# A change to a kernel

A Trainium2 kernel in raw Bass. Each change is traced through the code before it is run; then its result is given, and at the end why.

## The inputs

From the reference program:

~~~python
kernel_name = 'mk_hybrid_d2_jaxref_r8_c7c349'
~~~

The reference program's inputs, by name, type and shape:

~~~text
L0_attn_a_x: float32 [2, 1024, 256]
L0_attn_a_lora_start_indices: int32 [4]
L0_attn_a_Wq: float32 [256, 256]
L0_attn_a_Aq: float32 [4, 16, 256]
L0_attn_a_Bq: float32 [4, 256, 16]
L0_attn_a_Wk: float32 [256, 256]
L0_attn_a_Ak: float32 [4, 16, 256]
L0_attn_a_Bk: float32 [4, 256, 16]
L0_attn_a_Wv: float32 [256, 256]
L0_attn_a_Av: float32 [4, 16, 256]
L0_attn_a_Bv: float32 [4, 256, 16]
L0_attn_a_Wo: float32 [256, 256]
L0_attn_a_Ao: float32 [4, 16, 256]
L0_attn_a_Bo: float32 [4, 256, 16]
L0_attn_b_Wq: float32 [256, 256]
L0_attn_b_Wk: float32 [256, 256]
L0_attn_b_Wv: float32 [256, 256]
L0_attn_b_Wf: float32 [32, 256]
L0_attn_b_bf: float32 [32]
L0_attn_b_Wo: float32 [256, 256]
L0_ffn_lut: float32 [16]
L0_ffn_gate_idx: int32 [688, 256]
L0_ffn_up_idx: int32 [688, 256]
L0_ffn_down_idx: int32 [256, 688]
L1_attn_a_W_qkv: float32 [256, 768]
L1_attn_a_b_qkv: float32 [768]
L1_attn_a_W_out: float32 [256, 256]
L1_attn_a_b_out: float32 [256]
L1_attn_b_gamma: float32 [256]
L1_attn_b_beta: float32 [256]
L1_attn_b_W_in: float32 [256, 384]
L1_attn_b_b_in: float32 [384]
L1_attn_b_W_out: float32 [128, 256]
L1_attn_b_b_out: float32 [256]
L1_attn_b_W_skip: float32 [256, 256]
L1_attn_b_b_skip: float32 [256]
L1_ffn_W_fc: float32 [1024, 256]
L1_ffn_W_proj: float32 [256, 1024]
~~~

## The kernel

This version passes the check below. Parts that the changes do not touch are left out, as marked.

~~~python
from contextlib import ExitStack
import numpy as np
import concourse.bass as bass
from concourse import mybir
F32 = mybir.dt.float32
BF16 = mybir.dt.bfloat16
I32 = mybir.dt.int32
ACT = mybir.ActivationFunctionType
ALU = mybir.AluOpType
AX = mybir.AxisListType.X
P = 128
BATCH, SEQ, DIM = 2, 1024, 256
TILES = SEQ // P
KD = DIM // P
CHUNK = 512
CHUNKS = SEQ // CHUNK
# ... lines 17 to 20 left out
INTER = 688
# ... lines 22 to 25 left out
SCAN = 128
GH = 4
SLOTS = 4
# ... lines 29 to 31 left out
MROW = 96
NEG = -1e30
ONE_PAIR = float(np.array(0x3F803F80, np.uint32).view(np.float32))
class Phase:
    def __init__(self, nc, old):
        self.nc, self.old, self.ctx, self.mine = nc, old, ExitStack(), []
    def sem(self, name):
        s = self.ctx.enter_context(self.nc.semaphore(name))
        self.mine.append(s)
        return s
# ... lines 42 to 54 left out
def build(nc, io, out, upto=99):
    old = []
    with ExitStack() as ctx:
# ... lines 58 to 74 left out
        probs = sb("probs", [P, 4, 2, CHUNK])
# ... lines 76 to 82 left out
        aug_q = arena_q[:].bitcast(BF16).rearrange("p (s h t) -> p s h t", s=SLOTS, h=GH)
# ... lines 84 to 107 left out
        idb = sb("idb", [P, P], BF16)
        masks = sb("masks", [P, 2 * P], BF16)
        mask_q = masks[:, 0:P]
        mask_k = masks[:, P:2 * P]
# ... lines 112 to 116 left out
        ps = ctx.enter_context(nc.psum_tensor("ps", [P, 8, CHUNK], F32))
        def psb(bank, rows, cols):
            return ps[0:rows, bank, :].bitcast(BF16)[:, 0:cols]
        parts_d = nc.dram_tensor("parts_scratch", [2, KD, 3, P, SEQ], BF16, kind="Internal").ap()
        cparts_d = nc.dram_tensor("gates_scratch", [3, 32, SEQ], BF16, kind="Internal").ap()
        def prologue():
            with Phase(nc, old) as ph:
                ld_small, ld_w, ld_idx, ld_fc = [ph.sem(n) for n in ("ld_small", "ld_w", "ld_idx", "ld_fc")]
                idx_clear, picked, summed, pooled = [ph.sem(n) for n in ("idx_clear", "picked", "summed", "pooled")]
                id_ready = ph.sem("id_ready")
                absd, tern, tern_done, tr_ready, tr_free = [ph.sem(n) for n in ("absd", "tern", "tern_done", "tr_ready", "tr_free")]
# ... lines 128 to 131 left out
                pick = probs[:].rearrange("p a b c -> p (a b c)")
# ... lines 133 to 194 left out
                def _(dve):
# ... lines 196 to 211 left out
                    for m in range(2):
# ... lines 213 to 217 left out
                        steps = [
                            lambda: dve.tensor_reduce(s_sum, wabs.rearrange("p (g e) -> p g e", e=GROUP), AX, ALU.add),
# ... lines 220 to 236 left out
                def _(act):
                    act.wait_ge(ld_fc, 64)
                    act.activation(idb[:], idf[:], ACT.Copy).then_inc(id_ready, 1)
# ... lines 240 to 261 left out
                def _(pe):
                    pe.wait_ge(id_ready, 1)
                    for m in range(2):
                        pe.wait_ge(tern_done, m + 1)
                        for j in range(4):
# ... lines 267 to 269 left out
                            for k in range(KD):
                                for i in range(2):
# ... lines 272 to 277 left out
                                    t = pe.transpose(psb(q % 2, P, 1024)[:, at:at + P], src, idb[:])
                            t.then_inc(tr_ready, 1)
        def row_tiles(name, kind, w=None, bias=(), norms=1, store=False, row=None, fill_keys=None):
            with Phase(nc, old) as ph:
                sem = lambda s: ph.sem(f"{name}_{s}")
                x_in = [sem(f"x_in{t}") for t in range(TILES)] if kind == "load" else None
                turned_in, attnT_ready, po_ready, x_new = sem("turned_in"), sem("attnT_ready"), sem("po_ready"), sem("x_new")
                chain, pt_ready, pt_free, biased, stored = sem("chain"), sem("pt_ready"), sem("pt_free"), sem("biased"), sem("stored")
                var_ready, sd_ready, n_ready = ([sem(f"{s}{j}") for j in range(2)] for s in ("var_ready", "sd_ready", "n_ready"))
                filled = sem("filled")
                lora_ld, base_ld, lora_masked, delta_ready, w_ready = (sem(s) for s in ("lora_ld", "base_ld", "lora_masked", "delta_ready", "w_ready"))
# ... lines 289 to 293 left out
                def _(sp):
                    ph.clear_old(sp)
                    if kind == "load":
# ... lines 297 to 325 left out
                def _(pe):
# ... lines 327 to 332 left out
                    def project(t):
# ... lines 334 to 346 left out
                        for i, (lhsT, rhs) in enumerate(parts):
                            mm = pe.matmul(po, lhsT, rhs, start=(i == 0), stop=(i == len(parts) - 1))
                        mm.then_inc(po_ready, 1)
# ... lines 350 to 361 left out
                    for t in range(TILES + lag):
                        if kind == "attn" and t + 1 < TILES:
                            bring(t + 1)
                        if kind != "load" and t < TILES:
# ... lines 366 to 368 left out
                    if kind == "load":
                        pe.wait_ge(lora_masked, 4)
                        for a in range(4):
                            if a:
                                pe.wait_ge(w_ready, a)
                            for k in range(KD):
                                mm = pe.matmul(ps[:, 6, k * DIM:(k + 1) * DIM], la[:, a, k * P:(k + 1) * P], lb[:, a, :],
                                               start=True, stop=True)
                            mm.then_inc(delta_ready, 1)
                @block.vector
                def _(dve):
                    n_chain = [0]
                    def settle(ins):
                        n_chain[0] += 1
                        ins.then_inc(chain, 1)
                        dve.wait_ge(chain, n_chain[0])
                    def residual(t):
                        if kind == "load":
# ... lines 387 to 423 left out
                    if kind == "load":
                        dve.wait_ge(lora_ld, 32)
                        settle(dve.tensor_scalar(pick_row[:, 0:4], starts[:], row_no[:, 0:1], None, ALU.is_le))
                        settle(dve.tensor_reduce(pick_row[:, 4:5], pick_row[:, 0:4], AX, ALU.add))
# ... lines 428 to 469 left out
        def lut_hidden(name):
            with Phase(nc, old) as ph:
                gu_ready, silu_ready, h_ready = (ph.sem(f"{name}_{s}") for s in ("gu_ready", "silu_ready", "h_ready"))
                block = ph.block()
                jobs = [(i, c) for c in range(CHUNKS) for i in range(IT)]
                bank = lambda n: 2 * (n % 4)
# ... lines 476 to 479 left out
                def _(pe):
                    for n, (i, c) in enumerate(jobs):
# ... lines 482 to 484 left out
                        for g in range(2):
                            for k in range(KD):
                                mm = pe.matmul(ps[0:r, bank(n) + g, :], wgu[:, k, g * INTER + i * P:g * INTER + i * P + r],
                                               xnT[:, k, tok], start=(k == 0), stop=(k == KD - 1))
                        mm.then_inc(gu_ready, 1)
                @block.scalar
                def _(act):
                    for n, (i, c) in enumerate(jobs):
# ... lines 493 to 496 left out
                        act.activation(probs[0:r, n % 4, 0, :], ps[0:r, bank(n), :], ACT.Silu).then_inc(silu_ready, 1)
                @block.vector
                def _(dve):
                    for n, (i, c) in enumerate(jobs):
                        r, tok = min(P, INTER - i * P), slice(c * CHUNK, (c + 1) * CHUNK)
                        dve.wait_ge(silu_ready, n + 1)
                        dve.tensor_tensor(hT[0:r, i, tok], ps[0:r, bank(n) + 1, :], probs[0:r, n % 4, 0, :],
                                          ALU.mult).then_inc(h_ready, 1)
        def tern_hidden(name):
            with Phase(nc, old) as ph:
                f_ready, relu_ready, h_ready, sq_ready, ms_ready, chain, root_ready = (
                    ph.sem(f"{name}_{s}") for s in ("f_ready", "relu_ready", "h_ready", "sq_ready", "ms_ready", "chain", "root_ready"))
# ... lines 509 to 514 left out
                def _(pe):
                    def sums(c):
                        pe.wait_ge(sq_ready, HT * (c + 1))
                        for t in range(c * TILES // CHUNKS, (c + 1) * TILES // CHUNKS):
                            for m in range(HT):
                                mm = pe.matmul(ps[:, 7, t:t + 1], hsq[:, m, t * P:(t + 1) * P], onesf[:, 0:1],
                                               start=(m == 0), stop=(m == HT - 1))
                        mm.then_inc(ms_ready, 1)
                    for n, (m, c) in enumerate(jobs):
                        if n >= 4:
                            pe.wait_ge(h_ready, n - 3)
                        for k in range(KD):
                            mm = pe.matmul(ps[:, n % 4, :], w1T[:, k, m * P:(m + 1) * P], xnT[:, k, c * CHUNK:(c + 1) * CHUNK],
                                           start=(k == 0), stop=(k == KD - 1))
                        mm.then_inc(f_ready, 1)
# ... lines 530 to 537 left out
                def _(act):
                    for n, (m, c) in enumerate(jobs):
                        act.wait_ge(f_ready, n + 1)
                        if n >= 4:
                            act.wait_ge(h_ready, n - 3)
                        act.activation(probs[:, n % 4, 0, :], ps[:, n % 4, :], ACT.Relu).then_inc(relu_ready, 1)
                        if n:
                            square(act, n - 1)
                    square(act, len(jobs) - 1)
                    act.wait_ge(chain, 1)
                    act.activation(rms[:, 1, :], rms[:, 0, :], ACT.Sqrt).then_inc(root_ready, 1)
                @block.vector
                def _(dve):
                    for n, (m, c) in enumerate(jobs):
                        dve.wait_ge(relu_ready, n + 1)
                        dve.scalar_tensor_tensor(out=hT[:, m, c * CHUNK:(c + 1) * CHUNK], in0=ps[:, n % 4, :], scalar=0.0,
                                                 in1=probs[:, n % 4, 0, :], op0=ALU.max, op1=ALU.mult).then_inc(h_ready, 1)
                    dve.wait_ge(ms_ready, CHUNKS)
                    dve.tensor_scalar(rms[:, 0, :], ps[:, 7, 0:TILES], 1.0 / HIDDEN, float(np.finfo(np.float32).eps),
                                      ALU.mult, ALU.add).then_inc(chain, 1)
                    dve.wait_ge(root_ready, 1)
                    dve.reciprocal(rms[:, 2, :], rms[:, 1, :]).then_inc(chain, 1)
        def scan():
            with Phase(nc, old) as ph:
                g_ready, gate_done, one_minus, ab_ready, h_ready, y_ready = (
                    ph.sem(f"scan_{s}") for s in ("g_ready", "gate_done", "one_minus", "ab_ready", "h_ready", "y_ready"))
                block = ph.block()
                alpha, tc = probs[:, 0].rearrange("p a b -> p (a b)"), probs[:, 1].rearrange("p a b -> p (a b)")
                oma, ab = probs[:, 2].rearrange("p a b -> p (a b)"), probs[:, 3].rearrange("p a b -> p (a b)")
                hs = arena_k[:, 3072:3072 + SEQ]
                order = (0, 1, 2)
                @block.sync
                def _(sp):
                    ph.clear_old(sp)
                @block.tensor
                def _(pe):
                    for c in range(CHUNKS):
                        for e in order:
                            for k in range(KD):
                                mm = pe.matmul(ps[:, 3 * c + e, :], win[:, k, e * SCAN:(e + 1) * SCAN],
                                               uT[:, k, c * CHUNK:(c + 1) * CHUNK], start=(k == 0), stop=(k == KD - 1))
                            mm.then_inc(g_ready, 1)
                @block.scalar
                def _(act):
                    for c in range(CHUNKS):
                        tok = slice(c * CHUNK, (c + 1) * CHUNK)
                        act.wait_ge(g_ready, 3 * c + 1)
                        act.activation(alpha[:, tok], ps[:, 3 * c, :], ACT.Sigmoid, bias=bin_[:, 0:1]).then_inc(gate_done, 1)
                        act.wait_ge(g_ready, 3 * c + 3)
                        act.activation(tc[:, tok], ps[:, 3 * c + 2, :], ACT.Tanh, bias=bin_[:, 2:3]).then_inc(gate_done, 1)
                @block.vector
                def _(dve):
                    for c in range(CHUNKS):
                        tok = slice(c * CHUNK, (c + 1) * CHUNK)
                        dve.wait_ge(gate_done, 2 * c + 1)
                        dve.tensor_scalar(oma[:, tok], alpha[:, tok], -1.0, 1.0, ALU.mult, ALU.add).then_inc(one_minus, 1)
                        dve.wait_ge(g_ready, 3 * c + 2)
                        dve.scalar_tensor_tensor(out=ab[:, tok], in0=ps[:, 3 * c + 1, :], scalar=bin_[:, 1:2], in1=alpha[:, tok],
                                                 op0=ALU.add, op1=ALU.mult).then_inc(ab_ready, 1)
                        dve.wait_ge(one_minus, c + 1)
                        dve.wait_ge(ab_ready, c + 1)
                        dve.tensor_tensor_scan(hs[:, tok], oma[:, tok], ab[:, tok],
                                               hs[:, c * CHUNK - 1:c * CHUNK] if c else 0.0, ALU.mult, ALU.add).then_inc(h_ready, 1)
                        dve.wait_ge(gate_done, 2 * c + 2)
                        dve.wait_ge(h_ready, c + 1)
                        dve.tensor_tensor(yT[:, tok], hs[:, tok], tc[:, tok], ALU.mult).then_inc(y_ready, 1)
        PASS1 = []
        for half in range(2):
            for t in range(4 * half, TILES):
                n = min(P * (t + 1) - CHUNK * half, CHUNK)
                per = CHUNK // n if CHUNK // n != 3 else 2
                for h0 in range(0, GH, per):
                    PASS1.append((half, n, h0, per, t, t // 4 == half))
        PASS2 = [(c, j) for c in range(CHUNKS) for j in range(4 * (c + 1))]
        AHEAD = 0.2
        width = [(c + 1) * CHUNK - max(c * CHUNK, j * P) for c, j in PASS2]
        ends = [(sum(width[:k]) + width[k] * (i + 1) / 4) / sum(width) for k in range(len(PASS2)) for i in range(4)]
        DEAL = [[[] for _ in range(4)] for _ in PASS2]
        EARLY = 0
        for b in range(len(PASS1)):
            due = (b + 1) / len(PASS1) - AHEAD
            ahead = 1 if due > 0 else 2
            EARLY += ahead == 2
            at = min(i for i, e in enumerate(ends) if e > due + ahead - 1 - 1e-9)
            DEAL[at // 4][at % 4].append((ahead, b))
        LAST_MAX = max(k for k in range(len(PASS2)) for p in DEAL[k] if (1, len(PASS1) - 1) in p)
        TURN_MAX = LAST_MAX + 1
        JOBS = [(a, dt, c) for dt in range(KD) for c in range(CHUNKS) for a in range(2)]
        FIRST = len(JOBS) // KD
        done = lambda n: [("rot", n), ("rem1", n), ("rem2", n)]
        ORDER = [("qk", 0)]
        for n in range(1, 6):
            ORDER += [("qk", n)] + done(n - 1) + [("v", t) for t in (2 * n - 8, 2 * n - 7) if t >= 0]
        rest = [("qk", 6)] + done(5) + [("v", 4), ("qk", 7)] + done(6) + [("v", 5)] + done(7) + [("v", 6), ("v", 7)]
        for b in range(len(PASS1)):
            ORDER.append(("max", b))
            if b % 2 == 1 and rest:
                ORDER.append(rest.pop(0))
        ORDER += rest
        def attention(name, d, w, scale=1.0, q_scale=None, rope=False, bias=False, gates=False):
            heads = DIM // d
            groups = heads // GH
            in_tile = P // d
            M = d + 1
            rows1 = MROW
            rows2 = MROW + 3
            with Phase(nc, old) as ph:
                sem = lambda s: ph.sem(f"{name}_{s}")
                (p_ready, f_ready, r_ready, cos_ready, roped, src_ready, cast1, rem1, cast2, rem2, v_ready, v_kept,
                 z_ready, ones, gact, gdve, gstored) = (
                    sem(s) for s in ("p_ready", "f_ready", "r_ready", "cos_ready", "rope", "src_ready", "cast1", "rem1", "cast2",
                                     "rem2", "v_ready", "v_kept", "z_ready", "ones", "gact", "gdve", "gstored"))
                stored = [sem("stored_even"), sem("stored_odd")]
                loaded = [sem(f"loaded{s}") for s in range(SLOTS)]
                placed = [sem(f"placed{s}") for s in range(2)]
                filled, p1_ready, p1_max, mp_ready, turned, misc_free, mT_ready = (
                    sem(s) for s in ("filled", "p1_ready", "p1_max", "mp_ready", "turned", "misc_free", "mT_ready"))
                p2_ready, exp_done, pv_done, u_ready, normed, chain, clean = (
                    sem(s) for s in ("p2_ready", "exp_done", "pv_done", "u_ready", "normed", "chain", "clean"))
                block = ph.block()
                vh = v_aug[:, :, 0:heads * M].rearrange("p t (h e) -> p t h e", e=M)
                n_load = 2 * len(RUNS) + (1 if gates else 0)
                QK, ROT, V, ACC, MISC = 2, 4, 6, 6, 7
                two = lambda a: a.rearrange("p (b n) -> p b n", b=2)
                stage, stage_t = probs[:].rearrange("p a b n -> p (a b n)"), attn_tok[:].rearrange("p t n -> p (t n)")
                f, fcos, fsin, fsrc = (two(stage[:, i * 1024:(i + 1) * 1024]) for i in range(4))
                if not rope:
                    fsrc = f
                rem = u_sb
                pt = stage_t[:, 0:1536].bitcast(BF16).rearrange("p (b r n) -> p b r n", b=2, r=3)
                g_log, g_min, g_cum = (stage[0:32, i * SEQ:(i + 1) * SEQ] for i in (1, 2, 3))
                g_rem = g_log
                last = 2 * SEQ * (SLOTS - 1)
                g_pt = arena_k[0:32, last:last + 1536].bitcast(BF16).rearrange("p (r n) -> p r n", r=3)
                @block.sync
                def _(sp):
                    ph.clear_old(sp)
                    def store(n):
                        a, dt, c = JOBS[n]
                        sp.wait_ge(cast1, n + 1)
                        sp.wait_ge(cast2, n + 1)
                        sp.wait_ge(rem2, n + 1)
                        sp.dma_start(parts_d[a, dt, :, :, c * CHUNK:(c + 1) * CHUNK].rearrange("r p n -> p r n"),
                                     pt[:, n % 2]).then_inc(stored[n % 2], 16)
                    def load(g):
                        s, dt, h0 = g % SLOTS, g * GH // in_tile, g * GH % in_tile
                        if g >= SLOTS:
                            sp.wait_ge(p2_ready, 2 * len(PASS2) * (g - SLOTS + 1))
                        src = lambda side: parts_d[side, dt].rearrange("r (e h) t -> r e h t", h=in_tile)[:, :, h0:h0 + GH, :]
                        for part, (r, n) in enumerate(RUNS):
                            sp.dma_start(aug_q[r * d:(r + n) * d, s, :, :],
                                         src(0)[part].unsqueeze(0).to_broadcast([n, d, GH, SEQ])).then_inc(loaded[s], 16)
                            sp.dma_start(aug_k[r * d:(r + n) * d, s, :, :],
                                         src(1)[0:n].rearrange("r e h t -> (r e) h t")).then_inc(loaded[s], 16)
                        if gates:
                            if g == 0:
                                sp.wait_ge(gdve, 7)
                                sp.dma_start(cparts_d.rearrange("r p n -> p r n"), g_pt).then_inc(gstored, 16)
                                sp.wait_ge(gstored, 16)
                            sp.dma_start(aug_k[NP * d:NP * d + 3, s, :, :], cparts_d[:, g * GH:(g + 1) * GH, :]).then_inc(loaded[s], 16)
                    def place(g):
                        sp.wait_ge(mT_ready, g + 1)
                        sp.dma_start(aug_q[MROW:MROW + 3, g % SLOTS, :, :], mT[0:96, g % 2, :]).then_inc(placed[g % 2], 16)
                    for n in range(FIRST):
                        store(n)
                    for b in range(2):
                        sp.wait_ge(stored[b], 16 * FIRST // 2)
                    if gates:
                        sp.wait_ge(filled, 1)
                    for g in range(2):
                        load(g)
                    for n in range(FIRST, len(JOBS)):
                        store(n)
                    for b in range(2):
                        sp.wait_ge(stored[b], 16 * len(JOBS) // 2)
                    for g in range(2, SLOTS):
                        load(g)
                    place(0)
                    for g in range(groups):
                        if g + 1 < groups:
                            place(g + 1)
                        if g + SLOTS < groups:
                            load(g + SLOTS)
                @block.gpsimd
                def _(pool):
                    pool.memset(vh[:, :, :, 0:1], 1.0).then_inc(ones, 1)
                    if gates:
                        pool.wait_ge(ones, 1)
                        pool.memset(arena_q[0:MROW], ONE_PAIR).then_inc(filled, 1)
                    if rope:
                        for n, (a, dt, c) in enumerate(JOBS):
                            pool.wait_ge(f_ready, n + 1)
                            if n >= 2:
                                pool.wait_ge(src_ready, n - 1)
                            pool.tensor_tensor(fcos[:, n % 2], f[:, n % 2], cs[:, 0, c * CHUNK:(c + 1) * CHUNK],
                                               ALU.mult).then_inc(cos_ready, 1)
                @block.tensor
                def _(pe):
                    n1, n2, n_misc = [0], [0], [0]
                    def pass1(g, b):
                        half, n, h0, per, t, masked = PASS1[b]
                        i = n1[0]
                        n1[0] += 1
                        s = g % SLOTS
                        if b == 0:
                            pe.wait_ge(loaded[s], 16 * n_load * (g // SLOTS + 1))
                        if i >= 2:
                            pe.wait_ge(p1_max, i - 1)
                        bank = ps[:, i % 2, 0:per * n].rearrange("p (h n) -> p h n", h=per)
                        for h in range(per):
                            mm = pe.matmul(bank[:, h, :], aug_q[0:rows1, s, h0 + h, t * P:(t + 1) * P],
                                           aug_k[0:rows1, s, h0 + h, half * CHUNK:half * CHUNK + n],
                                           start=(h == 0), stop=(h == per - 1 and not masked), skip_group_check=True)
                        if masked:
                            mm = pe.matmul(bank[:, :, n - P:n], idb[:], mask_q.unsqueeze(1).to_broadcast([P, per, P]),
                                           start=False, stop=True, skip_group_check=True)
                        mm.then_inc(p1_ready, 1)
                    def pass2(g, k, pair):
                        c, j = PASS2[k]
                        s, q0 = g % SLOTS, max(c * CHUNK, j * P)
                        N = (c + 1) * CHUNK - q0
                        if k == 0 and pair == 0:
                            pe.wait_ge(placed[g % 2], 16 * (g // 2 + 1))
                        i = n2[0]
                        n2[0] += 1
                        if i >= 2:
                            pe.wait_ge(exp_done, i - 1)
                        for a in range(2):
                            h, bank = 2 * pair + a, 2 + 2 * (i % 2) + a
                            mm = pe.matmul(ps[:, bank, 0:N], aug_k[0:rows2, s, h, j * P:(j + 1) * P],
                                           aug_q[0:rows2, s, h, q0:q0 + N], start=True, stop=(j < 4 * c))
                            if j >= 4 * c:
                                mm = pe.matmul(ps[:, bank, 0:P], idb[:], mask_k, start=False, stop=True)
                        mm.then_inc(p2_ready, 1)
                    def values(g, k, pair):
                        c, j = PASS2[k]
                        q0 = max(c * CHUNK, j * P)
                        N = (c + 1) * CHUNK - q0
                        step = g * len(PASS2) + k
                        chunk = 2 * g + c
                        pe.wait_ge(exp_done, 2 * step + pair + 1)
                        if j == 0 and pair == 0 and chunk >= 1:
                            pe.wait_ge(u_ready, chunk)
                        if step == 0:
                            pe.wait_ge(clean, 1)
                        for h in (2 * pair, 2 * pair + 1):
                            i = 2 * step + pair
                            mm = pe.matmul(ps[32 * h:32 * h + M, ACC, q0 - c * CHUNK:CHUNK], vh[:, j, g * GH + h, :],
                                           probs[:, i % 4, h % 2, 0:N], start=(j == 0), stop=(j == 4 * c + 3))
                        mm.then_inc(pv_done, 1)
                    def turn_out(g, c):
                        pe.wait_ge(u_ready, 2 * g + c + 1)
                        if n_misc[0]:
                            pe.wait_ge(misc_free, n_misc[0])
                        n_misc[0] += 1
                        for t in range(4):
                            tr = pe.transpose(ps[:, MISC, t * P:(t + 1) * P], u_sb[:, c, t * P:(t + 1) * P], idf[:])
                        tr.then_inc(turned, 1)
                    def turn_max(g):
                        pe.wait_ge(mp_ready, g + 1)
                        if g == 0:
                            pe.wait_ge(v_kept, TILES)
                        if n_misc[0]:
                            pe.wait_ge(misc_free, n_misc[0])
                        n_misc[0] += 1
                        pe.transpose(psb(MISC, 96, P), mparts[:].rearrange("p r h t -> p (r h t)"), idb[:]).then_inc(turned, 1)
                    def gate_scores():
                        for c in range(CHUNKS):
                            for k in range(KD):
                                mm = pe.matmul(ps[0:32, V + c, :], wf[:, k, :], xnT[:, k, c * CHUNK:(c + 1) * CHUNK],
                                               start=(k == 0), stop=(k == KD - 1))
                            mm.then_inc(z_ready, 1)
                    def project(n):
                        a, dt, c = JOBS[n]
                        if n >= 2:
                            pe.wait_ge(f_ready, n - 1)
                        for k in range(KD):
                            mm = pe.matmul(ps[:, QK + n % 2, :], w[:, a, k, dt * P:(dt + 1) * P], xnT[:, k, c * CHUNK:(c + 1) * CHUNK],
                                           start=(k == 0), stop=(k == KD - 1))
                        mm.then_inc(p_ready, 1)
                    def rotate(n):
                        pe.wait_ge(f_ready, n + 1)
                        if n >= 2:
                            pe.wait_ge(roped, n - 1)
                        pe.matmul(ps[:, ROT + n % 2, :], rot[:], f[:, n % 2], start=True, stop=True).then_inc(r_ready, 1)
                    def token_values(t):
                        if gates and t == 0:
                            pe.wait_ge(gact, 1)
                            pe.wait_ge(gdve, 1)
                        if t >= 2:
                            pe.wait_ge(v_kept, t - 1)
                        for k in range(KD):
                            mm = pe.matmul(ps[:, V + t % 2, 0:DIM], xnT[:, k, t * P:(t + 1) * P], w[:, 2, k, :],
                                           start=(k == 0), stop=(k == KD - 1))
                        mm.then_inc(v_ready, 1)
                    for what, n in ORDER:
                        if what == "qk":
                            project(n)
                            if n == 1 and gates:
                                gate_scores()
                        elif what == "rot" and rope:
                            rotate(n)
                        elif what == "v":
                            token_values(n)
                        elif what == "max":
                            pass1(0, n)
                    turn_max(0)
                    pe.wait_ge(f_ready, len(JOBS))
                    if rope:
                        pe.wait_ge(roped, len(JOBS))
                    for b in range(EARLY):
                        pass1(1, b)
                    for g in range(groups):
                        for k in range(len(PASS2)):
                            before = (g, k - 1) if k else (g - 1, len(PASS2) - 1)
                            for place in range(4):
                                if place < 2:
                                    pass2(g, k, place)
                                elif before[0] >= 0:
                                    values(*before, place - 2)
                                for ahead, b in DEAL[k][place]:
                                    if g + ahead < groups:
                                        pass1(g + ahead, b)
                            if k == 5:
                                turn_out(g, 0)
                            if k == 1 and g:
                                turn_out(g - 1, 1)
                            if k == TURN_MAX and g + 1 < groups:
                                turn_max(g + 1)
                    for pair in range(2):
                        values(groups - 1, len(PASS2) - 1, pair)
                    turn_out(groups - 1, 1)
                @block.scalar
                def _(act):
                    n2 = [0]
                    def project(n):
                        a, dt, c = JOBS[n]
                        act.wait_ge(p_ready, n + 1)
                        if n >= 2:
                            act.wait_ge(rem1, n - 1)
                            if rope:
                                act.wait_ge(r_ready, n - 1)
                                act.wait_ge(cos_ready, n - 1)
                        kw = {"bias": bqk[:, a, dt:dt + 1]} if bias else {}
                        if a == 0 and q_scale is not None:
                            kw["scale"] = q_scale
                        act.activation(f[:, n % 2], ps[:, QK + n % 2, :], ACT.Identity, **kw).then_inc(f_ready, 1)
                    def cast_hi(n):
                        act.wait_ge(src_ready if rope else f_ready, n + 1)
                        if n >= 2:
                            act.wait_ge(stored[n % 2], 16 * (n // 2))
                        act.activation(pt[:, n % 2, 0], fsrc[:, n % 2], ACT.Copy).then_inc(cast1, 1)
                    def cast_mid(n):
                        act.wait_ge(rem1, n + 1)
                        act.activation(pt[:, n % 2, 1], rem[:, n % 2], ACT.Copy).then_inc(cast2, 1)
                    def keep_values(t):
                        if t == 0:
                            act.wait_ge(ones, 1)
                        act.wait_ge(v_ready, t + 1)
                        act.activation(vh[:, t, :, 1:], ps[:, V + t % 2, 0:DIM].rearrange("p (h e) -> p h e", e=d),
                                       ACT.Copy).then_inc(v_kept, 1)
                    def gate_logs():
                        zb = ps[0:32, V:V + 2, :].rearrange("p a b -> p (a b)")
                        act.wait_ge(z_ready, CHUNKS)
                        act.activation(g_log, zb, ACT.Abs, bias=bf[:]).then_inc(gact, 1)
                        act.wait_ge(gact, 1)
                        act.activation(g_log, g_log, ACT.Exp, scale=-1.0).then_inc(gact, 1)
                        act.wait_ge(gact, 2)
                        act.activation(g_log, g_log, ACT.Ln, bias=1.0).then_inc(gact, 1)
                    for what, n in ORDER:
                        if what == "qk":
                            project(n)
                        elif what == "rot":
                            cast_hi(n)
                        elif what == "rem1":
                            cast_mid(n)
                            if n == 0 and gates:
                                gate_logs()
                        elif what == "v" and not bias:
                            keep_values(n)
                    act.wait_ge(rem2, len(JOBS))
                    if gates:
                        act.wait_ge(gdve, 7)
                    def keep(g, c):
                        act.wait_ge(pv_done, 2 * (g * len(PASS2) + 4 * (1 + 2 * c)))
                        if 2 * g + c >= 2:
                            act.wait_ge(normed, 2 * g + c - 1)
                        act.activation(u_sb[:, c, :], ps[:, ACC, :], ACT.Copy).then_inc(u_ready, 1)
                    for g in range(groups):
                        for k, (c, j) in enumerate(PASS2):
                            N = (c + 1) * CHUNK - max(c * CHUNK, j * P)
                            for pair in range(2):
                                i = n2[0]
                                n2[0] += 1
                                act.wait_ge(p2_ready, i + 1)
                                if i >= 4:
                                    act.wait_ge(pv_done, i - 3)
                                b = 2 + 2 * (i % 2)
                                act.activation(probs[:, i % 4, :, 0:N], ps[:, b:b + 2, 0:N], ACT.Exp, scale=scale).then_inc(exp_done, 1)
                            if k == 4:
                                keep(g, 0)
                            if k == 0 and g:
                                keep(g - 1, 1)
                    keep(groups - 1, 1)
                @block.vector
                def _(dve):
                    n1, n_chain, n_turned = [0], [0], [0]
                    def settle(ins):
                        n_chain[0] += 1
                        ins.then_inc(chain, 1)
                        dve.wait_ge(chain, n_chain[0])
                    def maxima(g, b):
                        half, n, h0, per, t, masked = PASS1[b]
                        i = n1[0]
                        n1[0] += 1
                        dve.wait_ge(p1_ready, i + 1)
                        dve.tensor_reduce(mx[:, g % 2, half, t, h0:h0 + per],
                                          ps[:, i % 2, 0:per * n].rearrange("p (h n) -> p h n", h=per), AX, ALU.max).then_inc(p1_max, 1)
                    def minus_max(g):
                        dve.wait_ge(p1_max, n1[0])
                        m = mx[:, g % 2]
                        settle(dve.tensor_tensor(m[:, 0, 4:, :], m[:, 0, 4:, :], m[:, 1, 4:, :], ALU.max))
                        settle(dve.tensor_scalar(nm[:], m[:, 0].rearrange("p t h -> p h t"), -1.0, None, ALU.mult))
                        if g:
                            dve.wait_ge(mT_ready, g)
                        settle(dve.tensor_copy(mparts[:, 0], nm[:]))
                        settle(dve.tensor_tensor(nres[:], nm[:], mparts[:, 0], ALU.subtract))
                        settle(dve.tensor_copy(mparts[:, 1], nres[:]))
                        dve.tensor_tensor(mparts[:, 2], nres[:], mparts[:, 1], ALU.subtract).then_inc(mp_ready, 1)
                    def keep_max(g):
                        n_turned[0] += 1
                        dve.wait_ge(turned, n_turned[0])
                        if g >= 2:
                            dve.wait_ge(placed[g % 2], 16 * (g // 2))
                        dve.tensor_copy(mT[0:96, g % 2, :], psb(MISC, 96, P)).then_inc(mT_ready, 1)
                        dve.wait_ge(mT_ready, g + 1)
                        dve.engine_nop().then_inc(misc_free, 1)
                    def normalise(g, c):
                        n_turned[0] += 1
                        dve.wait_ge(turned, n_turned[0])
                        o = ps[:, MISC, :].rearrange("p (t h e) -> p t h e", t=4, h=GH)
                        settle(dve.reciprocal(rec[:], o[:, :, :, 0]))
                        if g == 0 and c == 0:
                            for b in range(2):
                                dve.wait_ge(stored[b], 16 * len(JOBS) // 2)
                        dst = attn_tok[:, 4 * c:4 * c + 4, g * GH * d:(g + 1) * GH * d].rearrange("p t (h e) -> p t h e", h=GH)
                        dve.tensor_tensor(dst, o[:, :, :, 1:M], rec[:].unsqueeze(3).to_broadcast([P, 4, GH, d]), ALU.mult).then_inc(normed, 1)
                        dve.wait_ge(normed, 2 * g + c + 1)
                        dve.engine_nop().then_inc(misc_free, 1)
                    def source(n):
                        c = JOBS[n][2]
                        dve.wait_ge(r_ready, n + 1)
                        dve.tensor_tensor(fsin[:, n % 2], ps[:, ROT + n % 2, :], cs[:, 1, c * CHUNK:(c + 1) * CHUNK],
                                          ALU.mult).then_inc(roped, 1)
                        dve.wait_ge(roped, n + 1)
                        dve.wait_ge(cos_ready, n + 1)
                        if n >= 2:
                            dve.wait_ge(cast1, n - 1)
                            dve.wait_ge(rem1, n - 1)
                        dve.tensor_tensor(fsrc[:, n % 2], fcos[:, n % 2], fsin[:, n % 2], ALU.add).then_inc(src_ready, 1)
                        dve.wait_ge(src_ready, n + 1)
                    def first_rest(n):
                        dve.wait_ge(cast1, n + 1)
                        if n >= 2:
                            dve.wait_ge(rem2, n - 1)
                        dve.tensor_tensor(rem[:, n % 2], fsrc[:, n % 2], pt[:, n % 2, 0], ALU.subtract).then_inc(rem1, 1)
                    def last_rest(n):
                        dve.wait_ge(cast2, n + 1)
                        dve.tensor_tensor(pt[:, n % 2, 2], rem[:, n % 2], pt[:, n % 2, 1], ALU.subtract).then_inc(rem2, 1)
                    def biased_values(t):
                        dve.wait_ge(v_ready, t + 1)
                        if t == 0:
                            dve.wait_ge(ones, 1)
                        dve.tensor_tensor(vh[:, t, :, 1:], ps[:, V + t % 2, 0:DIM].rearrange("p (h e) -> p h e", e=d),
                                          bv[:].rearrange("p (h e) -> p h e", e=d), ALU.add).then_inc(v_kept, 1)
                    def gate_sums():
                        zb = ps[0:32, V:V + 2, :].rearrange("p a b -> p (a b)")
                        dve.wait_ge(z_ready, CHUNKS)
                        dve.wait_ge(gact, 1)
                        dve.tensor_scalar(g_min, zb, bf[:], 0.0, ALU.add, ALU.min).then_inc(gdve, 1)
                        dve.wait_ge(gdve, 1)
                        dve.tensor_scalar(g_min, g_min, -1.0, None, ALU.mult).then_inc(gdve, 1)
                        dve.wait_ge(gdve, 2)
                        dve.wait_ge(gact, 3)
                        dve.tensor_tensor_scan(g_cum, g_min, g_log, 0.0, ALU.add, ALU.add).then_inc(gdve, 1)
                        dve.wait_ge(gdve, 3)
                        dve.tensor_copy(g_pt[:, 0], g_cum).then_inc(gdve, 1)
                        dve.wait_ge(gdve, 4)
                        dve.tensor_tensor(g_rem, g_cum, g_pt[:, 0], ALU.subtract).then_inc(gdve, 1)
                        dve.wait_ge(gdve, 5)
                        dve.tensor_copy(g_pt[:, 1], g_rem).then_inc(gdve, 1)
                        dve.wait_ge(gdve, 6)
                        dve.tensor_tensor(g_pt[:, 2], g_rem, g_pt[:, 1], ALU.subtract).then_inc(gdve, 1)
                    for what, n in ORDER:
                        if what == "rot" and rope:
# ... lines 1033 to 1044 left out
                    dve.memset(ps[:, ACC, :], 0.0).then_inc(clean, 1)
                    minus_max(0)
                    keep_max(0)
                    for b in range(EARLY):
                        maxima(1, b)
                    for g in range(groups):
                        for k in range(len(PASS2)):
                            for place in range(4):
                                for ahead, b in DEAL[k][place]:
                                    if g + ahead < groups:
                                        maxima(g + ahead, b)
                                        if b == len(PASS1) - 1:
# ... lines 1057 to 1061 left out
                            if k == TURN_MAX and g + 1 < groups:
                                keep_max(g + 1)
                    normalise(groups - 1, 1)
# ... lines 1065 to 1068 left out
        with nc.Fori(0, BATCH) as row:
            steps = [
                lambda: row_tiles("in", "load", row=row, fill_keys="ones"),
                lambda: attention("attA", 16, wA, scale=0.25, rope=True),
# ... lines 1073 to 1114 left out
def lay_out(i):
# ... lines 1116 to 1125 left out
    arrays = {
        "x": g["L0_attn_a_x"],
        "wA": np.concatenate([eh(T(a(f"W{n}")), hd) if n in "qk" else T(a(f"W{n}")) for n in "qkvo"]),
        "loraA": np.concatenate([a(f"A{n}").reshape(LR, DIM) for n in "qkvo"]),
        "loraB": np.concatenate([eh(lb(n), hd) if n in "qk" else lb(n) for n in "qkvo"]),
        "starts": a("lora_start_indices"),
        "wB": np.concatenate([eh(T(b(f"W{n}")), 8) if n in "qk" else T(b(f"W{n}")) for n in "qkvo"]),
# ... lines 1133 to 1157 left out
~~~

## The check

Each version is built for the chip and then run in the instruction-level simulator with its race detector on. The run must end, and the outputs must be finite and agree with the reference within bounds. A version can fail by a data race, a semaphore race, a deadlock, NaN or inf, wrong values, a read of memory that it has not written, or a refusal by the build. The simulator fills memory that was never written with NaN and refuses most reads of bytes that still belong to an earlier tile.

## Change 1, to the kernel above

~~~diff
--- before.py
+++ after.py
@@ -609,6 +609,7 @@
                 for h0 in range(0, GH, per):
                     PASS1.append((half, n, h0, per, t, t // 4 == half))
         PASS2 = [(c, j) for c in range(CHUNKS) for j in range(4 * (c + 1))]
+        DIAGONAL = [j >= 4 * c for c, j in PASS2]
         AHEAD = 0.2
         width = [(c + 1) * CHUNK - max(c * CHUNK, j * P) for c, j in PASS2]
         ends = [(sum(width[:k]) + width[k] * (i + 1) / 4) / sum(width) for k in range(len(PASS2)) for i in range(4)]
@@ -652,8 +653,8 @@
                 placed = [sem(f"placed{s}") for s in range(2)]
                 filled, p1_ready, p1_max, mp_ready, turned, misc_free, mT_ready = (
                     sem(s) for s in ("filled", "p1_ready", "p1_max", "mp_ready", "turned", "misc_free", "mT_ready"))
-                p2_ready, exp_done, pv_done, u_ready, normed, chain, clean = (
-                    sem(s) for s in ("p2_ready", "exp_done", "pv_done", "u_ready", "normed", "chain", "clean"))
+                p2_ready, exp_done, cut, pv_done, u_ready, normed, chain, clean = (
+                    sem(s) for s in ("p2_ready", "exp_done", "cut", "pv_done", "u_ready", "normed", "chain", "clean"))
                 block = ph.block()
                 vh = v_aug[:, :, 0:heads * M].rearrange("p t (h e) -> p t h e", e=M)
                 n_load = 2 * len(RUNS) + (1 if gates else 0)
@@ -731,6 +732,15 @@
                                 pool.wait_ge(src_ready, n - 1)
                             pool.tensor_tensor(fcos[:, n % 2], f[:, n % 2], cs[:, 0, c * CHUNK:(c + 1) * CHUNK],
                                                ALU.mult).then_inc(cos_ready, 1)
+                    for g in range(groups):
+                        for k in range(len(PASS2)):
+                            if DIAGONAL[k]:
+                                for pair in range(2):
+                                    i = 2 * (g * len(PASS2) + k) + pair
+                                    pool.wait_ge(exp_done, i + 1)
+                                    diagonal = probs[:, i % 4, :, 0:P]
+                                    pool.affine_select(diagonal, diagonal, pattern=[[0, 2], [1, P]], compare_op=ALU.is_ge,
+                                                       fill=0.0, base=0, channel_multiplier=-1).then_inc(cut, 1)
                 @block.tensor
                 def _(pe):
                     n1, n2, n_misc = [0], [0], [0]
@@ -765,9 +775,7 @@
                         for a in range(2):
                             h, bank = 2 * pair + a, 2 + 2 * (i % 2) + a
                             mm = pe.matmul(ps[:, bank, 0:N], aug_k[0:rows2, s, h, j * P:(j + 1) * P],
-                                           aug_q[0:rows2, s, h, q0:q0 + N], start=True, stop=(j < 4 * c))
-                            if j >= 4 * c:
-                                mm = pe.matmul(ps[:, bank, 0:P], idb[:], mask_k, start=False, stop=True)
+                                           aug_q[0:rows2, s, h, q0:q0 + N], start=True, stop=True)
                         mm.then_inc(p2_ready, 1)
                     def values(g, k, pair):
                         c, j = PASS2[k]
@@ -775,7 +783,10 @@
                         N = (c + 1) * CHUNK - q0
                         step = g * len(PASS2) + k
                         chunk = 2 * g + c
-                        pe.wait_ge(exp_done, 2 * step + pair + 1)
+                        if j >= 4 * c:
+                            pe.wait_ge(cut, DIAGONAL[:k].count(True) * 2 + 16 * g + pair + 1)
+                        else:
+                            pe.wait_ge(exp_done, 2 * step + pair + 1)
                         if j == 0 and pair == 0 and chunk >= 1:
                             pe.wait_ge(u_ready, chunk)
                         if step == 0:
~~~

### Trace

1. Hunks in order.
   - Hunk 1 adds the Python list `DIAGONAL`, one flag per entry of `PASS2`.
   - Hunk 2 adds a semaphore `cut` to each attention phase.
   - Hunk 3 adds a Pool loop that rewrites `probs[:, i % 4, :, 0:P]` in place with `affine_select`.
   - Hunk 4 removes the PE matmul that added `mask_k` into `ps[:, bank, 0:P]`, and closes the score matmul with `stop=True`.
   - Hunk 5 makes `values` wait on `cut` for diagonal blocks and on `exp_done` for the others.

2. `DIAGONAL`. `PASS2` holds c=0, j=0..3 (k=0..3) and c=1, j=0..7 (k=4..11). `j >= 4 * c` is true for k=0..3 and k=8..11, so there are 8 true flags. Two pairs each make 16 increments per group, which matches the `16 * g` in the wait.

3. `cut` counts. Pool walks g, k, pair in order.
   - At g=0, k=0, pair 0: i=0, Pool waits `exp_done` >= 1 and raises `cut` to 1. PE waits 0+0+0+1 = 1.
   - At g=0, k=8, pair 1: i=17, Pool waits `exp_done` >= 18. Four earlier diagonal blocks gave 8, so `cut` reaches 10. PE waits 4*2+0+1+1 = 10.
   - At g=1, k=0, pair 0: i=24, Pool waits `exp_done` >= 25 and `cut` becomes 17. PE waits 0+16+0+1 = 17.
   - For the last g=G, k=11, pair 1: PE waits 14+16G+2 = 16(G+1), the full total.

   Only Pool increments `cut`, and its total rises in the order the consumer counts. The semaphore is created through `ph.sem`, as the others are.

4. Are the accesses to `probs` ordered? ACT writes slot `i % 4`, then increments `exp_done`. Pool waits `exp_done` >= i+1 before its in-place access, and PE waits for that Pool instruction through `cut`. Reuse by i+4 has `act.wait_ge(pv_done, i - 3)` with that later index, so it waits for pv_done >= i+1, the PE read of the same slot. That PE read followed `cut`. For non-diagonal steps Pool does not touch the slot and `exp_done` remains the edge. No pair of accesses is left open.

5. Pool neighbours. The Trainium skill (GPSIMD Engine Reference) warns that consecutive Pool instructions are not a barrier between Q7 cores. Successive `affine_select` instructions touch different slots or are separated by the ACT reuse chain, and each partition is read and written in place. The earlier rope write to `fcos` also lies in `probs`. ACT starts the exponentials after `act.wait_ge(rem2, len(JOBS))`, whose chain passes through `src_ready` and `cos_ready` for every job, and Pool then follows `exp_done`. The `gates` memset is on `arena_q`, not `probs`.

6. Can the new wait form a cycle? PE issues pass2 for step k, then `values` for step k-1. For step 1, PE has issued i=2 and i=3 before waiting for `cut` 1. ACT can finish i=0 without any `pv_done`, and Pool then needs only `exp_done` 1. At i=4 ACT needs `pv_done` 1, which comes from that `values`. Pool has no wait on PE itself. The chain ACT, Pool, PE advances.

7. Operand legality. `probs` is SBUF, so the GpSimd ban on PSUM is respected. The view is [128, 2, 128], and the pattern `[[0, 2], [1, P]]` has the same two free dims. Partition comes from dim 0. The score matmul has `aug_k` as its stationary operand, so output partitions are keys and columns are queries. For diagonal steps q0 = j*P, so column x is query j*P+x. The condition x - p >= 0 keeps queries at or after the key and fills 0.0 elsewhere. Columns P..N are later queries and are all legal. N is at least 128 (j=3 and j=7), so 0:P lies within what ACT wrote.

8. PSUM grouping. Each bank receives one matmul with start and stop both true, and `mm.then_inc(p2_ready, 1)` still follows the second head. Nothing else in the PSUM grouping depended on the removed accumulation.

9. What does ACT now exponentiate? Formerly future keys carried the mask before `ACT.Exp`, so they fell to zero. Now `act.activation(probs[:, i % 4, :, 0:N], ps[:, b:b + 2, 0:N], ACT.Exp, scale=scale)` sees raw future scores. The subtracted maximum comes from pass 1, which still adds `mask_q`. It therefore bounds only causal keys and gives no bound on the upper triangle.

10. Size of that exponent without gates: a difference of two query-key products times the scale, with `scale=0.25` for attA. Only an extreme spread would exceed about 88.7, the fp32 overflow point of exp. This is unlikely from the printed lines.

11. Size with gates. `gate_logs` and `gate_sums` form g_min = -min(z, 0) and g_log = ln(1 + exp(-|z|)). The scan `dve.tensor_tensor_scan(g_cum, g_min, g_log, 0.0, ALU.add, ALU.add)` accumulates both, so `g_cum` is the running sum of -log sigmoid(z), always rising along tokens. It enters as three rows of `aug_k` against rows of ones in `aug_q`, so key j carries +g_cum[j].
    - For query i and a future key j the exponent is about s_ij - s_ii + g_cum[j] - g_cum[i].
    - Inside one diagonal tile j - i reaches 127. At z near 0 each step adds 0.693, giving 88.0. For z with unit spread the mean step is near 0.8, giving about 102.
    - Both are at or above the limit once score differences over 32 heads and 16 diagonal tiles are included.

    A strongly positive `bf` would keep the steps small. The drawn values and the gated call are left out.

12. What becomes of an inf? The fill at each such position is 0.0, chosen by comparison of indices. A select discards the inf, and PE would then read finite numbers. The Trainium skill does not describe `affine_select`'s arithmetic on inf. Even with a clean select, `probs` holds inf between the ACT write and the Pool write, which is an inf on the way. If the fill were done by multiplying, inf times 0 would be NaN and reach `values`.

13. Weighing. Synchronisation, counts, geometry and operand placement all close. The one open place is the exponential of uncut future scores in the gated phase, where the rising `g_cum` pushes the exponent past fp32 range unless the gate bias is clearly positive. The forecast is inf in `probs` during the gated attention. The chance of a pass rests on milder gates, or on the inf being overwritten unnoticed.

Verdict before the run: it produces NaN or inf (chance of passing: 40 in 100).

### Result

The version produced NaN or inf.

~~~text
NonfiniteError: dt.float32@ps_set+1024:[[4096, 128], [1, 1024]]_acted has 14326 nonfinite elements, 10.92987060546875%
~~~

## Trying a fix

Step 9 found it: `ACT.Exp` takes future scores that the maximum does not bound. Offset 1024 is bank 2 of `ps`; 1024 columns are two heads at N=512. Those hold 16256 future entries; 14326 became nonfinite. ACT must cap diagonal scores at zero before exponentiating.

~~~diff
--- before.py
+++ after.py
@@ -654,6 +654,6 @@
                 filled, p1_ready, p1_max, mp_ready, turned, misc_free, mT_ready = (
                     sem(s) for s in ("filled", "p1_ready", "p1_max", "mp_ready", "turned", "misc_free", "mT_ready"))
-                p2_ready, exp_done, cut, pv_done, u_ready, normed, chain, clean = (
-                    sem(s) for s in ("p2_ready", "exp_done", "cut", "pv_done", "u_ready", "normed", "chain", "clean"))
+                p2_ready, exp_done, capped, cut, pv_done, u_ready, normed, chain, clean = (
+                    sem(s) for s in ("p2_ready", "exp_done", "capped", "cut", "pv_done", "u_ready", "normed", "chain", "clean"))
                 block = ph.block()
                 vh = v_aug[:, :, 0:heads * M].rearrange("p t (h e) -> p t h e", e=M)
@@ -927,4 +927,5 @@
                         elif what == "v" and not bias:
                             keep_values(n)
+                    n_capped = [0]
                     act.wait_ge(rem2, len(JOBS))
                     if gates:
@@ -945,5 +946,12 @@
                                     act.wait_ge(pv_done, i - 3)
                                 b = 2 + 2 * (i % 2)
-                                act.activation(probs[:, i % 4, :, 0:N], ps[:, b:b + 2, 0:N], ACT.Exp, scale=scale).then_inc(exp_done, 1)
+                                weights = probs[:, i % 4, :, 0:N]
+                                if DIAGONAL[k]:
+                                    act.activation(weights, ps[:, b:b + 2, 0:N], ACT.Relu, scale=-1.0).then_inc(capped, 1)
+                                    n_capped[0] += 1
+                                    act.wait_ge(capped, n_capped[0])
+                                    act.activation(weights, weights, ACT.Exp, scale=-scale).then_inc(exp_done, 1)
+                                else:
+                                    act.activation(weights, ps[:, b:b + 2, 0:N], ACT.Exp, scale=scale).then_inc(exp_done, 1)
                             if k == 4:
                                 keep(g, 0)
~~~

Relu of the negated score gives max(-x, 0), so Exp with `-scale` sees min(x, 0) and yields at most 1. Causal scores are already at most zero up to rounding, and Pool still zeroes future entries. The slot is free through `pv_done`, and `capped` orders ACT's two instructions. Risks are one more semaphore per phase, an `affine_select` perhaps not yet exercised, and nonfinite values from elsewhere; none looks likely. Chance of passing: 83 in 100.

The patched version passed the check.

The run confirms that capping diagonal scores at zero leaves no nonfinite result, and that Pool's select with its `cut` waits passes; the patched version was not run on a chip. It does not show which phase overflowed. The patch cures the fault and keeps the change, at the price of a second ACT instruction and a `capped` wait per diagonal pair. "ACT must cap diagonal scores at zero" is too strong: any bound before `ACT.Exp` would do that leaves the causal scores as they are and keeps the scaled exponent below about 88.7.

## Why change 1 failed

The rule comes from the message: a nonfinite activation result is refused at ACT, so a later `fill=0.0` does not excuse it. Before the change, the `mask_k` matmul made future scores very negative before `ACT.Exp`; without it they reach `ACT.Exp` with only a maximum over causal keys subtracted, which does not bound them.

For a chip (not run) the matter is open: an index select would discard inf.

The trace in hindsight. Steps 9 and 13 decided it.

Step 11 is loose in two places. By itself 127·0.693 = 88.0 lies below 88.7; it passes the limit only with the score differences that the step adds, and the printed lines give no size for those. A head has 8 diagonal tiles in one batch row (k=0..3 and k=8..11), so "16 diagonal tiles" holds only over both rows.

Its unit-spread gate was a guess. At 0.8 per token, overflow starts near 111 tokens ahead, about 306 positions in two heads, far short of 14326. If the gates are the source, their real slope is likely much steeper. The gated call and gate values are left out, and no run names the phase.

The result settles step 12 for the checker: it stops at ACT, before Pool. The counts in steps 2, 3, 4 and 6 recompute correctly, and the patched version passed with them unchanged.

To carry over. When a causal mask moves from before an exponential to after it, check whether the subtracted maximum also covers the masked positions. If it does not, bound those exponents, cumulative gate terms included, against fp32 overflow.
